# A change to a kernel

A Trainium2 kernel in raw Bass. Each change is traced through the code before it is run; then its result is given, and at the end why.

## The inputs

From the reference program:

~~~python
kernel_name = 'mk_conv_seq_d4_conv_nchw512_r2_d4b286'
~~~

The reference program's inputs, by name, type and shape:

~~~text
x: float32 [1, 256, 32, 32]
L0_conv_w_qkv: float32 [384, 256]
L0_conv_w_proj: float32 [256, 128]
L0_conv_b_proj: float32 [256]
L0_conv_pos_bias: float32 [1, 8, 16, 16]
L0_conv_gamma: float32 [256]
L0_conv_beta: float32 [256]
L1_conv_gn_gamma: float32 [256]
L1_conv_gn_beta: float32 [256]
L1_conv_wq: float32 [256, 256]
L1_conv_bq: float32 [256]
L1_conv_wk: float32 [256, 256]
L1_conv_bk: float32 [256]
L1_conv_wv: float32 [256, 256]
L1_conv_bv: float32 [256]
L1_conv_wo: float32 [256, 256]
L1_conv_bo: float32 [256]
L2_conv_gamma: float32 [256]
L2_conv_beta: float32 [256]
L2_conv_w_qkv: float32 [768, 256]
L2_conv_b_qkv: float32 [768]
L2_conv_w_proj: float32 [256, 256]
L2_conv_b_proj: float32 [256]
L3_conv_Wq: float32 [128, 256]
L3_conv_bq: float32 [128]
L3_conv_Wk: float32 [128, 256]
L3_conv_bk: float32 [128]
L3_conv_Wv: float32 [256, 256]
L3_conv_bv: float32 [256]
L3_conv_Ws: float32 [32, 256]
L3_conv_bs: float32 [32]
L3_conv_We: float32 [32, 256]
L3_conv_be: float32 [32]
~~~

## The kernel

This version passes the check below. Parts that the changes do not touch are left out, as marked.

~~~python
from contextlib import ExitStack
import concourse.bass as bass
from concourse import mybir
F32 = mybir.dt.float32
F32R = mybir.dt.float32r
ALU = mybir.AluOpType
ACT = mybir.ActivationFunctionType
AX = mybir.AxisListType
P = 128
C = 256
KC = C // P
N = 1024
HALF = 512
NH = 8
TILES = N // P
DP = 32
LAYERS = 3
HEAD_DIM = (16, 32, 32)
HEADS_B = 4
BLOCKS = 2 * NH // HEADS_B
UNITS_L = BLOCKS * HEADS_B
STEPS = UNITS_L * TILES
LEAD = 16
A_RING = 3
B_RING = 2
PAIRS = TILES // 2
E_SLOTS = 34
SUM_SLOTS = 16
SLOTS = 5
POS_ROWS = 4
ROWS_A = tuple(3 * d + (POS_ROWS if d == 16 else 0) for d in HEAD_DIM)
NORM_GROUP = 8
EPS_LN = 1e-5
EPS_GN = (None, 1e5, 1e-5)
L3_DIM = 32
L3_QKS = 128 + 128 + L3_DIM
L3_COLS = L3_QKS + C
L3_STACK = 3 * L3_DIM
RES = 16
W_COLS = (3 * 128 + C, 4 * C, 4 * C)
REC_PARTS = (8, 8, 2, 2)
REC_STEP = 62
def unit_of(j):
    b, u = j // HEADS_B, j % HEADS_B
    g, f = b // 2, b % 2
    return b, u, g, f, HEADS_B * g + u
def pair_step(b, k):
    return 32 * b + 28 + 8 * k if b < BLOCKS - 1 else min(32 * b + 28 + 2 * k, STEPS)
def slot_plan():
    free, done, plan, at = list(range(E_SLOTS)), 0, [], {}
    for s in range(STEPS):
        if not free:
            b, k = done // PAIRS, done % PAIRS
            free += [at[32 * b + 8 * u + t] for u in range(HEADS_B) for t in (2 * k, 2 * k + 1)]
            done += 1
        at[s] = free.pop(0)
        plan.append((at[s], done))
    return plan
def sum_plan():
    free, done, plan = list(range(SUM_SLOTS)), 0, {}
    for j in range(UNITS_L):
        for k in range(PAIRS):
            if not free:
                b, kk = done // PAIRS, done % PAIRS
                free += [plan[HEADS_B * b + u, kk][0] for u in range(HEADS_B)]
                done += 1
            plan[j, k] = (free.pop(0), done)
    return plan
def attention_chain(nc, x, w0, w1, w2, w3, pos_bias, cols, row3, out):
    ctx = ExitStack()
    with ctx:
        def sb(name, shape, dt=F32):
            return ctx.enter_context(nc.sbuf_tensor(name, shape, dt))
        def sem(name):
            return ctx.enter_context(nc.semaphore(name))
        X = sb("X", [P, KC, N])
        att = sb("att", [P, KC, N])
        XN = att
# ... lines 79 to 82 left out
        q_stack = sb("q_stack", [P, SLOTS, N], F32R)
        k_stack = sb("k_stack", [P, SLOTS, N], F32R)
        V = sb("V", [P, TILES, NH * DP])
        E = sb("E", [P, E_SLOTS, HALF])
        SUMS = sb("SUMS", [P, SUM_SLOTS, HALF])
        ones = sb("ones", [P, P])
# ... lines 89 to 93 left out
        W = [W0, W12, W12]
# ... lines 95 to 119 left out
        posH = SUMS[0:NH, 8:10, :].rearrange("p a n -> p (a n)")
        posL = SUMS[0:NH, 10:12, :].rearrange("p a n -> p (a n)")
        SQ = SUMS[:, 0:4, :].rearrange("p (c a) n -> p c (a n)", c=KC)
        XT = E[:, 0:5, :].rearrange("p a n -> p (a n)")[:, 0:TILES * (C + 1)].rearrange("p (t c) -> p t c", t=TILES)
        OUT = E[:, 8:12, :].rearrange("p (c a) n -> p c (a n)", c=KC)
        QK = V
        QK_prod = SUMS[:, 0:2, :].rearrange("p a (t d) -> p (a t) d", d=P)
        QS = att[:, 0, 0:TILES * L3_DIM].rearrange("p (t d) -> p t d", t=TILES)
# ... lines 128 to 133 left out
        S = ctx.enter_context(nc.psum_tensor("S", [P, 6, HALF], F32))
        A = S[:, 0:A_RING, :]
        B = S[:, A_RING:A_RING + B_RING, :]
        T = S[:, 5, :]
        PV = ctx.enter_context(nc.psum_tensor("PV", [P, HALF], F32))
        M = ctx.enter_context(nc.psum_tensor("M", [P, HALF], F32))
        B_PROJ, GAM, BET = [(0, 1), (12, 13), (24, 25)], [(2, 3), (14, 15), (26, 27)], [(4, 5), (16, 17), (28, 29)]
        BQ, BK, BV = [None, (6, 7), (18, 19)], [None, (8, 9), (20, 21)], [None, (10, 11), (22, 23)]
        BE = 30
        x_in, cols_in, w_in, w_v, w_o, pos_dma, row_in, out_dma = (
            [sem(f"x_in{i}") for i in range(2)], sem("cols_in"), [sem(f"w_in{l}") for l in range(4)], sem("w_v"),
            sem("w_o"), sem("pos_dma"), sem("row_in"), sem("out_dma"))
        const_set, ones_set, v_ones = sem("const_set"), sem("ones_set"), sem("v_ones")
        pool_chain, dve_chain = sem("pool_chain"), sem("dve_chain")
        pos_ready, pos_rows, one_rows_in = sem("pos_ready"), sem("pos_rows"), sem("one_rows_in")
        xn_ready = sem("xn_ready")
        proj_done, v_out, high_ready, split_ready = sem("proj_done"), sem("v_out"), sem("high_ready"), sem("split_ready")
        stack_dma = [sem(f"stack_dma{h}") for h in range(NH)]
        second_dma = [sem(f"second_dma{h}") for h in range(HEADS_B)]
        a_done, a_used = sem("a_done"), sem("a_used")
        negmax_ready, rows_done, rows_used = sem("negmax_ready"), sem("rows_done"), sem("rows_used")
        shift_dma = [sem(f"shift_dma{i}") for i in range(2)]
        b_done, e_ready = sem("b_done"), sem("e_ready")
        sum_ready, den_done, pv_done = sem("sum_ready"), sem("den_done"), sem("pv_done")
# ... lines 158 to 172 left out
        UNITS = [[("q", 0, 0), ("k", 0, 0), ("k", 0, 1), ("q", 0, 1), ("v", 0, 4), ("v", 4, 4)]]
# ... lines 174 to 179 left out
        def qk_count(l, n):
            return QK0[l] + sum(x[0] != "v" for x in UNITS[l][:n + 1])
        def v_count(l, n):
            return V0[l] + sum(x[0] == "v" for x in UNITS[l][:n + 1])
        EARLY = (6, 7, 7)
        LATE_PE = [{}] + 2 * [{-15: (7, 0), -13: (7, 1), -3: (8, 0), -1: (8, 1), 1: (9, 0), 3: (9, 1),
                               5: (10, 0), 7: (10, 1), 9: (11, 0), 11: (11, 1)}]
        LATE_ACT = [{}] + 2 * [{0: 8, 4: 9, 8: 10, 12: 11}]
        LATE_DVE = [{}] + 2 * [{2: 8, 6: 9, 10: 10, 14: 11}]
        def proj_bank(n):
            return (B[:, 0, :], B[:, 1, :], PV[:, :], M[:, :])[n] if n < 4 else (PV[:, :], M[:, :])[n % 2]
        def stack_dmas(l, h):
            return 6 + (POS_ROWS if l == 0 and h >= SLOTS else 0)
        def stack_count(l, h):
            return 16 * sum(stack_dmas(i, h) for i in range(l + 1))
        def second_count(l):
            return 16 * 3 * (l + 1)
        def slot_of(h):
            return h % SLOTS
        E_PLAN, SUM_PLAN = slot_plan(), sum_plan()
        PAIRS_L = BLOCKS * PAIRS
        SUMS_L = UNITS_L * PAIRS - 1
        def sum_count(l, j, k):
            return (l - 1) * SUMS_L + min(PAIRS * j + k + 1, SUMS_L)
        PAIR_AT = {}
        for b_ in range(BLOCKS):
            for k_ in range(PAIRS):
                PAIR_AT.setdefault(pair_step(b_, k_), []).append((b_, k_))
        REC_L = sum(REC_PARTS)
        def rec_count(l, b):
            return REC_L * l + sum(REC_PARTS[:b + 1])
        PV_OUTS, DEN_OUTS = (4, 3, 3), 3
        def pv_count(l, b):
            return sum(PV_OUTS[:l]) + b + 1
        p0 = 3 * HEAD_DIM[0]
        QKS_BANK, XT_BANK = (0, 2), (4, 5)
        KE_BANK = (1, 3)
        FINAL = (0, 2, 4, 5)
        UNIT_ORDER = (0, 2, 1, 3)
        QUARTER = HALF // 2
        block = ctx.enter_context(nc.Block())
        def head_row(l, h):
            return 16 * h if l == 0 else DP * (h % 4)
        def load_q(eng, l, h, cs, done):
            p, d, slot = head_row(l, h), HEAD_DIM[l], slot_of(h)
            for blk, src in ((0, qH), (1, qH), (2, qL)):
                eng.dma_start(q_stack[d * blk:d * (blk + 1), slot, cs].bitcast(F32),
                              src[p:p + d, cs].bitcast(F32)).then_inc(done, 16)
        def load_k(eng, l, h):
            p, d, slot = head_row(l, h), HEAD_DIM[l], slot_of(h)
            for blk, src in ((0, kH), (2, kH), (1, kL)):
                eng.dma_start(k_stack[d * blk:d * (blk + 1), slot, :].bitcast(F32),
                              src[p:p + d, :].bitcast(F32)).then_inc(stack_dma[h], 16)
        @block.sync
        def _(sp):
            sp.dma_start(W0[:, :, 0:2 * P], w0[:, :, 0:2 * P]).then_inc(w_in[0], 16)
            for half in range(2):
                sp.dma_start(X[:, :, HALF * half:HALF * (half + 1)],
                             x[:, :, HALF * half:HALF * (half + 1)].rearrange("c p n -> p c n")).then_inc(x_in[half], 16)
            sp.dma_start(W0[:, :, 2 * P:], w0[:, :, 2 * P:]).then_inc(w_v, 16)
            for part, src in enumerate((posH, posL)):
                sp.wait_ge(pos_ready, part + 1)
                for dst, r in ((q_stack, p0 + 2 + part), (k_stack, p0 + part)):
                    sp.dma_start(dst[r:r + 1, 0:SLOTS, :].bitcast(F32), src[0:SLOTS, :]).then_inc(pos_rows, 16)
            def shift_rows(l, j):
                m = UNITS_L * l + j
                _, _, _, f, h = unit_of(j)
                for r in range(2):
                    sp.wait_ge(rows_used, 2 * m + r + 1)
                    row = ROWS_A[l] + r
                    sp.dma_start(q_stack[row:row + 1, slot_of(h), HALF * f:HALF * (f + 1)].bitcast(F32)
                                 .rearrange("o (t c) -> o t c", t=4),
                                 mHL[:, m % 2, r, :].bitcast(F32)).then_inc(shift_dma[m % 2], 16)
            def load_pos(h):
                for part, src in enumerate((posH, posL)):
                    for dst, r in ((q_stack, p0 + 2 + part), (k_stack, p0 + part)):
                        sp.dma_start(dst[r:r + 1, slot_of(h), :].bitcast(F32), src[h:h + 1, :]).then_inc(stack_dma[h], 16)
            first, second, both = slice(0, HALF), slice(HALF, N), slice(0, N)
            for l in range(LAYERS):
                if l:
                    sp.wait_ge(b_done, STEPS * l)
                sp.wait_ge(split_ready, QK0[l] + 1)
                load_q(sp, l, 0, first, stack_dma[0])
# ... lines 263 to 278 left out
                if l == 0:
                    sp.dma_start(W12[:, :, :], w1).then_inc(w_in[1], 16)
                    sp.dma_start(bias3[:, :], row3.to_broadcast([P, L3_COLS])).then_inc(row_in, 16)
                if l == 1:
                    sp.dma_start(W3[:, :, :], w3).then_inc(w_in[3], 16)
# ... lines 284 to 287 left out
                for h in range(4, NH):
                    if h >= SLOTS:
                        sp.wait_ge(b_done, STEPS * l + 32 + TILES * (h - SLOTS + 1))
                        if l == 0:
                            load_pos(h)
# ... lines 293 to 300 left out
            for n in range(4):
                sp.wait_ge(fin_act if n % 2 else fin_dve, n // 2 + 1)
                sp.dma_start(out[n // 2, :, HALF * (n % 2):HALF * (n % 2 + 1)],
                             OUT[:, n // 2, HALF * (n % 2):HALF * (n % 2 + 1)]).then_inc(out_dma, 16)
            sp.wait_ge(out_dma, 64)
        @block.gpsimd
        def _(pool):
            pool.dma_start(pos_in[:, :, :], pos_bias[0]).then_inc(pos_dma, 16)
            pool.memset(ones[:, :], 1.0).then_inc(ones_set, 1)
            pool.wait_ge(ones_set, 1)
            for dst, r in ((q_stack, p0), (k_stack, p0 + 2), (k_stack, p0 + POS_ROWS), (k_stack, ROWS_A[1])):
                pool.dma_start(dst[r:r + 2, :, :].bitcast(F32), ones[0:2 * SLOTS * N // P, :]).then_inc(one_rows_in, 16)
            pool.memset(ident[:, :], 0.0).then_inc(pool_chain, 1)
            pool.memset(V[:, :, :], 1.0).then_inc(v_ones, 1)
            pool.memset(group_avg[:, :], 1.0 / NORM_GROUP).then_inc(pool_chain, 1)
            pool.memset(chan_avg[:, :], 1.0 / C).then_inc(const_set, 1)
            pool.memset(gather[:, :], 0.0).then_inc(pool_chain, 1)
            pool.memset(eps[:, 0:1], EPS_LN).then_inc(const_set, 1)
            pool.memset(eps[:, 1:2], EPS_GN[1]).then_inc(const_set, 1)
            pool.memset(eps[:, 2:3], EPS_GN[2]).then_inc(const_set, 1)
            pool.wait_ge(pool_chain, 3)
            pool.affine_select(out=ident[:, :], in_=ident[:, :], compare_op=ALU.not_equal, fill=1.0, base=0,
                               pattern=[[-1, P]], channel_multiplier=1).then_inc(const_set, 1)
            ga = group_avg[:, :].rearrange("p (g j) -> p g j", j=NORM_GROUP)
            pool.affine_select(out=ga, in_=ga, compare_op=ALU.is_ge, fill=0.0, base=0,
                               pattern=[[-NORM_GROUP, P // NORM_GROUP], [0, NORM_GROUP]],
                               channel_multiplier=1).then_inc(pool_chain, 1)
            pool.wait_ge(pool_chain, 4)
            pool.affine_select(out=ga, in_=ga, compare_op=ALU.is_ge, fill=0.0, base=NORM_GROUP - 1,
                               pattern=[[NORM_GROUP, P // NORM_GROUP], [0, NORM_GROUP]],
                               channel_multiplier=-1).then_inc(const_set, 1)
            gt = gather[:, :].rearrange("p (g j) -> p g j", j=DP)
            pool.affine_select(out=gt, in_=gt, compare_op=ALU.not_equal, fill=1.0, base=-DP // 2,
                               pattern=[[-DP, P // DP], [0, DP]], channel_multiplier=1).then_inc(const_set, 1)
            def normalise(l, b):
                g, f = b // 2, b % 2
                pool.wait_ge(rec_ready, rec_count(l, b))
                pool.tensor_tensor(att[:, g, HALF * f:HALF * (f + 1)], pv_sb[:, :], rec_sb[:, :],
                                   ALU.mult).then_inc(att_ready, 1)
            for l in range(LAYERS):
                if l == 0:
                    for b in range(BLOCKS - 1):
                        normalise(l, b)
                    continue
                for j in range(UNITS_L):
                    for k in range(PAIRS):
                        if j == UNITS_L - 1 and k == PAIRS - 1:
                            continue
                        s = TILES * j + 2 * k
                        slot, freed = SUM_PLAN[j, k]
                        pool.wait_ge(e_ready, STEPS * l + s + 2)
                        if freed:
                            pool.wait_ge(den_done, PAIRS_L * (l - 1) + freed)
                        pool.tensor_tensor(SUMS[:, slot, :], E[:, E_PLAN[s][0], :], E[:, E_PLAN[s + 1][0], :],
                                           ALU.add).then_inc(sum_ready, 1)
                    if j in (9, 13):
                        normalise(l, (j - 9) // 4)
                normalise(l, 2)
        @block.scalar
        def _(act):
            act.dma_start(col[:, :], cols).then_inc(cols_in, 16)
            def project_out(l, n):
                kind, c, half = UNITS[l][n]
                act.wait_ge(proj_done, UNIT0[l] + n + 1)
                src = proj_bank(n)
                if kind == "v":
                    t, tiles = c, half
                    if l == 0:
                        act.activation(V[:, t:t + tiles, :].rearrange("p t (h d) -> p t h d", d=DP)[:, :, :, 0:16],
                                       src.rearrange("p (t h d) -> p t h d", t=tiles, d=16),
                                       ACT.Copy).then_inc(v_out, 1)
                    else:
                        act.activation(V[:, t:t + tiles, :], src.rearrange("p (t d) -> p t d", t=tiles),
                                       ACT.Copy).then_inc(v_out, 1)
                    return
                high = (qH if kind == "q" else kH)[:, HALF * half:HALF * (half + 1)]
                if c:
                    for h in range(HEADS_B):
                        act.wait_ge(stack_dma[h], stack_count(l, h))
                        if kind == "q":
                            act.wait_ge(second_dma[h], second_count(l))
                scale = 0.25 if kind == "q" and l == 0 else 1.0
                bias = 0.0
                if l:
                    i = (BQ if kind == "q" else BK)[l][c]
                    bias = col[:, i:i + 1]
                act.activation(high, src, ACT.Identity, bias=bias, scale=scale).then_inc(high_ready, 1)
            def probabilities(l, s):
                v = STEPS * l + s
                slot, freed = E_PLAN[s]
                if freed:
                    act.wait_ge(pv_done, PAIRS_L * l + freed)
                act.wait_ge(b_done, v + 1)
                act.activation(E[:, slot, :], B[:, v % B_RING, :], ACT.Exp,
                               scale=1.0 if l == 0 else float(HEAD_DIM[l]) ** -0.5).then_inc(e_ready, 1)
            def numerators_out(l, b):
                act.wait_ge(pv_done, PAIRS_L * l + PAIRS * (b + 1))
                act.wait_ge(att_ready, (BLOCKS - 1) * l + min(b, BLOCKS - 1))
                act.activation(pv_sb[:, :], PV[:, :], ACT.Copy).then_inc(pv_out, 1)
            def denominators_out(l, b):
                if l == 0:
                    act.wait_ge(gathered, b + 1)
                else:
                    act.wait_ge(den_done, PAIRS_L * (l - 1) + PAIRS * (b + 1))
                if l + b:
                    act.wait_ge(rec_ready, rec_count(l, b - 1) if b else REC_L * l)
                act.activation(den_sb[:, :], M[:, :], ACT.Copy).then_inc(den_out, 1)
            for l in range(LAYERS):
                if l == 0:
# ... lines 410 to 426 left out
                    act.activation(spare[:, 1:2], eps[:, 0:1], ACT.Exp).then_inc(eps_read, 1)
                for n in range(8 if l else 6):
                    if l == 0 and n == 4:
                        act.wait_ge(v_ones, 1)
                    project_out(l, n)
                for s in range(STEPS):
                    probabilities(l, s)
                    if s in LATE_ACT[l]:
                        project_out(l, LATE_ACT[l][s])
                    if s >= 54 and (s - 54) % 32 == 0:
                        numerators_out(l, (s - 54) // 32)
                        if l:
                            denominators_out(l, (s - 54) // 32)
                    if l == 0 and s >= 60 and (s - 60) % 32 == 0:
                        denominators_out(l, (s - 60) // 32)
                if l == 0:
                    numerators_out(l, BLOCKS - 1)
                if l < 2:
                    if l == 0:
                        act.wait_ge(const_set, 7)
                    else:
                        act.wait_ge(eps_read, 2)
                    act.activation(spare[:, 0:1], eps[:, 0:1], ACT.Sqrt).then_inc(eps_read, 1)
            act.wait_ge(pv_done, PAIRS_L * LAYERS)
            act.wait_ge(sum_ready, SUMS_L * 2)
            act.wait_ge(den_done, PAIRS_L * 2)
            act.activation(XT[:, :, C:C + 1], ones[:, 0:TILES].rearrange("p (t o) -> p t o", o=1), ACT.Copy).then_inc(xt_used, 1)
            for t in range(TILES):
                act.wait_ge(xt_done, t + 1)
                act.activation(XT[:, t, 0:C], S[:, XT_BANK[t % 2], 0:C], ACT.Copy).then_inc(xt_used, 1)
            act.wait_ge(gate_sums, TILES)
            act.activation(gate[:, 1, :], gate[:, 0, :], ACT.Exp, scale=-1.0 / 128).then_inc(gate_exp, 1)
            def key_out(half):
                cs = slice(HALF * half, HALF * (half + 1))
                act.wait_ge(ke_done, half + 1)
                act.activation(Ke[:, cs], S[L3_DIM:2 * L3_DIM, KE_BANK[half], :], ACT.Identity,
                               bias=col[L3_DIM:2 * L3_DIM, BE:BE + 1]).then_inc(ke_used, 1)
                act.activation(ke_stack[:, cs], S[0:L3_STACK, KE_BANK[half], :], ACT.Identity,
                               bias=col[0:L3_STACK, BE:BE + 1]).then_inc(ke_used, 1)
# ... lines 466 to 471 left out
            for u in (1, 3):
                act.wait_ge(vo_done, u + 1)
                act.activation(OUT[:, u // 2, HALF:N], S[:, FINAL[u], :], ACT.Copy).then_inc(fin_act, 1)
        @block.vector
        def _(dve):
            chain = [0]
            def link(ins):
                chain[0] += 1
                ins.then_inc(dve_chain, 1)
                dve.wait_ge(dve_chain, chain[0])
            dve.wait_ge(pos_dma, 16)
            pv_rows = pos_v[:, :, :].rearrange("p (y two) x -> p y two x", two=2)
            link(dve.tensor_scalar(pos_t[:, 0:RES, :], pos_in[:, :, :], 0.25, None, ALU.mult))
            link(dve.tensor_scalar(pos_t[:, RES:2 * RES, :], pos_in[:, :, :], 0.75, None, ALU.mult))
            quarter, most = pos_t[:, 0:RES, :], pos_t[:, RES:2 * RES, :]
            link(dve.tensor_tensor(pv_rows[:, 1:RES, 0, :], most[:, 1:RES, :], quarter[:, 0:RES - 1, :], ALU.add))
            link(dve.tensor_tensor(pv_rows[:, 0:RES - 1, 1, :], most[:, 0:RES - 1, :], quarter[:, 1:RES, :], ALU.add))
            link(dve.tensor_copy(pv_rows[:, 0, 0, :], pos_in[:, 0, :]))
            link(dve.tensor_copy(pv_rows[:, RES - 1, 1, :], pos_in[:, RES - 1, :]))
            pos_x = pos.rearrange("p (y x two) -> p y x two", y=2 * RES, two=2)
# ... lines 492 to 497 left out
            link(dve.tensor_copy(pos_x[:, :, RES - 1, 1], pos_v[:, :, RES - 1]))
            dve.tensor_copy(posH.bitcast(F32R), pos).then_inc(pos_ready, 1)
            dve.wait_ge(pos_ready, 1)
            dve.tensor_tensor(posL.bitcast(F32R), pos, posH, ALU.subtract).then_inc(pos_ready, 1)
            dve.wait_ge(cols_in, 16)
            def split(l, n):
                kind, c, half = UNITS[l][n]
                high, low = (qH, qL) if kind == "q" else (kH, kL)
                cs = slice(HALF * half, HALF * (half + 1))
                if l == 0:
                    scalar, op = (0.25 if kind == "q" else 1.0), ALU.mult
                else:
                    i = (BQ if kind == "q" else BK)[l][c]
                    scalar, op = col[:, i:i + 1], ALU.add
                dve.wait_ge(high_ready, qk_count(l, n))
                dve.scalar_tensor_tensor(out=low[:, cs], in0=proj_bank(n), scalar=scalar, in1=high[:, cs].bitcast(F32),
                                         op0=op, op1=ALU.subtract).then_inc(split_ready, 1)
            def maxima(l, i):
                j, r = i // TILES, i % TILES
                m, n = UNITS_L * l + j, STEPS * l + i
                dve.wait_ge(a_done, n + 1)
                if r == 0 and m >= 2:
                    dve.wait_ge(negmax_ready, m - 1)
                at = 4 * (r % 2) + r // 2
                dve.tensor_reduce(max8[:, m % 2, at:at + 1], A[:, n % A_RING, :], AX.X, ALU.max,
                                  negate=True).then_inc(a_used, 1)
                if r == TILES - 1:
                    dve.wait_ge(a_used, n + 1)
                    if m >= 2:
                        dve.wait_ge(rows_done, m - 1)
                    dve.tensor_tensor(negmax[:, m % 2, :], max8[:, m % 2, 0:4], max8[:, m % 2, 4:8],
                                      ALU.min).then_inc(negmax_ready, 1)
            def max_rows(l, j):
                m = UNITS_L * l + j
                dve.wait_ge(rows_done, m + 1)
                if m >= 2:
                    dve.wait_ge(shift_dma[m % 2], 32 * (m // 2))
                dve.tensor_copy(mHL[:, m % 2, 0, :], T[0:4, 0:P]).then_inc(rows_used, 1)
                dve.wait_ge(rows_used, 2 * m + 1)
                dve.tensor_tensor(mHL[:, m % 2, 1, :], T[0:4, 0:P], mHL[:, m % 2, 0, :].bitcast(F32),
                                  ALU.subtract).then_inc(rows_used, 1)
            def reciprocals(l, b, part):
                wide = HALF // REC_PARTS[b]
                cs = slice(wide * part, wide * (part + 1))
                if part == 0:
                    dve.wait_ge(att_ready, (BLOCKS - 1) * l + min(b, BLOCKS - 1))
                    if b < BLOCKS - 1:
                        dve.wait_ge(den_out, DEN_OUTS * l + b + 1)
                    elif l == 0:
                        dve.wait_ge(gathered, BLOCKS)
                    else:
                        dve.wait_ge(den_done, PAIRS_L * l)
                    if b == 0 and l:
                        dve.wait_ge(att_tail, 2 * l)
                dve.reciprocal(rec_sb[:, cs], den_sb[:, cs] if b < BLOCKS - 1 else M[:, cs]).then_inc(rec_ready, 1)
            def last_block(l):
                for part in range(2):
                    reciprocals(l, BLOCKS - 1, part)
                    cs = slice(QUARTER * part, QUARTER * (part + 1))
                    dve.wait_ge(pv_done, PAIRS_L * (l + 1))
                    dve.wait_ge(rec_ready, REC_L * l + sum(REC_PARTS[:-1]) + part + 1)
                    dve.tensor_tensor(att[:, KC - 1, HALF + QUARTER * part:HALF + QUARTER * (part + 1)], PV[:, cs],
                                      rec_sb[:, cs], ALU.mult).then_inc(att_tail, 1)
# ... lines 561 to 579 left out
            def unit_stats(u):
                dve.bn_stats(stats[:, u // 2, u % 2, :],
                             X[:, u // 2, HALF * (u % 2):HALF * (u % 2 + 1)]).then_inc(stats_in, 1)
# ... lines 583 to 655 left out
            dve.wait_ge(parts_done, 1)
            dve.tensor_copy(G_parts, PV[:, 0:C + 1]).then_inc(parts_used, 1)
            def key_low(half):
                cs = slice(HALF * half, HALF * (half + 1))
                mid = slice(L3_DIM, 2 * L3_DIM)
                dve.wait_ge(ke_used, 2 * (half + 1))
                dve.tensor_tensor(ke_stack[mid, cs], Ke[:, cs], ke_stack[mid, cs].bitcast(F32),
                                  ALU.subtract).then_inc(ke_ready, 1)
# ... lines 664 to 667 left out
            dve.tensor_reduce(esum[:, 0, :], M[:, P:P + KC * L3_DIM].rearrange("p (c d) -> p c d", c=KC), AX.X, ALU.max,
                              negate=True).then_inc(max_ready, 1)
            key_low(0)
            dve.wait_ge(en_exp, 2)
# ... lines 672 to 686 left out
        def _(pe):
            def keep_warm(n):
                for _ in range(n):
                    pe.matmul(PV[:, 0:P], ones[:, :], ones[:, :], start=True, stop=True)
            def projection(l, n, chunks=range(2)):
                kind, c, half = UNITS[l][n]
                src = X if l == 0 else XN
                bank = proj_bank(n)
                if n >= 4 and 0 in chunks:
                    if UNITS[l][n - 2][0] == "v":
                        pe.wait_ge(v_out, v_count(l, n - 2))
                    else:
                        pe.wait_ge(split_ready, qk_count(l, n - 2))
                if kind == "v":
                    t, tiles = c, half
                    wide = HALF // tiles
                    for j in range(tiles):
                        if 2 * j // tiles not in chunks:
                            continue
                        for kc in range(KC):
                            mm = pe.matmul(bank[:, wide * j:wide * (j + 1)],
                                           src[:, kc, P * (t + j):P * (t + j + 1)],
                                           W[l][:, kc, 2 * wide:3 * wide], start=(kc == 0), stop=(kc == KC - 1))
                else:
                    wide = P if l == 0 else C
                    off = (0 if kind == "q" else wide) + P * c
                    for kc in chunks:
                        mm = pe.matmul(bank, W[l][:, kc, off:off + P],
                                       src[:, kc, HALF * half:HALF * (half + 1)],
                                       start=(kc == 0), stop=(kc == KC - 1))
                if 1 in chunks:
                    mm.then_inc(proj_done, 1)
            def scores_for_max(l, i):
                j, r = i // TILES, i % TILES
                _, _, g, f, h = unit_of(j)
                n, slot = STEPS * l + i, slot_of(h)
                if r == 0:
                    pe.wait_ge(stack_dma[h], stack_count(l, h))
                    if f and g == 0:
                        pe.wait_ge(second_dma[h], second_count(l))
                if n >= A_RING:
                    pe.wait_ge(a_used, n - A_RING + 1)
                q0, k0 = HALF * f + P * (r // 2), HALF * (r % 2)
                pe.matmul(A[:, n % A_RING, :], q_stack[0:ROWS_A[l], slot, q0:q0 + P],
                          k_stack[0:ROWS_A[l], slot, k0:k0 + HALF], start=True, stop=True).then_inc(a_done, 1)
            def transpose_max(l, j):
                m = UNITS_L * l + j
                pe.wait_ge(negmax_ready, m + 1)
                if m:
                    pe.wait_ge(rows_used, 2 * m)
                pe.transpose(T[0:4, 0:P], negmax[:, m % 2, :], ident[:, :]).then_inc(rows_done, 1)
            def scores(l, s):
                j, t = s // TILES, s % TILES
                _, _, _, f, h = unit_of(j)
                v, m, slot, rows = STEPS * l + s, UNITS_L * l + j, slot_of(h), ROWS_A[l] + 2
                if t == 0:
                    pe.wait_ge(shift_dma[m % 2], 32 * (m // 2 + 1))
                if v >= B_RING:
                    pe.wait_ge(e_ready, v - B_RING + 1)
                pe.matmul(B[:, v % B_RING, :], k_stack[0:rows, slot, P * t:P * (t + 1)],
                          q_stack[0:rows, slot, HALF * f:HALF * (f + 1)],
                          start=True, stop=True).then_inc(b_done, 1)
            def values(l, b, k):
                pe.wait_ge(e_ready, STEPS * l + 32 * b + 24 + 2 * k + 2)
                if k == 0 and b:
                    pe.wait_ge(pv_out, pv_count(l, b - 1))
                for t in (2 * k, 2 * k + 1):
                    for u in range(HEADS_B):
                        h = HEADS_B * (b // 2) + u
                        mm = pe.matmul(PV[DP * u:DP * (u + 1), :], V[:, t, DP * h:DP * (h + 1)],
                                       E[:, E_PLAN[32 * b + 8 * u + t][0], :], start=(t == 0), stop=(t == TILES - 1))
                mm.then_inc(pv_done, 1)
            def denominators(l, b, k):
                if k == 0 and b:
                    pe.wait_ge(den_out, DEN_OUTS * l + b)
                last = b == BLOCKS - 1 and k == PAIRS - 1
                pe.wait_ge(sum_ready, sum_count(l, 4 * b + 3, k))
                if last:
                    pe.wait_ge(e_ready, STEPS * (l + 1))
                groups = [(u, SUMS[:, SUM_PLAN[HEADS_B * b + u, k][0], :]) for u in range(HEADS_B - (1 if last else 0))]
                if last:
                    groups += [(HEADS_B - 1, E[:, E_PLAN[STEPS - 2 + i][0], :]) for i in range(2)]
                for i, (u, rhs) in enumerate(groups):
                    mm = pe.matmul(M[DP * u:DP * (u + 1), :], ones[:, 0:DP], rhs, start=(k == 0),
                                   stop=(k == PAIRS - 1 and not (last and i == HEADS_B - 1)))
                mm.then_inc(den_done, 1)
            def gather_sums(b):
                pe.wait_ge(pv_out, b + 1)
                if b:
                    pe.wait_ge(den_out, b)
                pe.matmul(M[:, :], gather[:, :], pv_sb[:, :], start=True, stop=True).then_inc(gathered, 1)
            pe.wait_ge(ones_set, 1)
            keep_warm(18)
            for l in range(LAYERS):
# ... lines 781 to 783 left out
                else:
                    keep_warm(14)
                    pe.wait_ge(stat_ready, 3 * l - 1)
                    pe.matmul(M[:, 2:4], group_avg[:, :], mv[:, :, 0], start=True, stop=True).then_inc(stat_done, 1)
                    keep_warm(3)
                    pe.wait_ge(stat_ready, 3 * l)
                    pe.matmul(M[:, 4:6], group_avg[:, :], gsmall[:, 3, :], start=True, stop=True).then_inc(stat_done, 1)
                    keep_warm(6)
                    pe.wait_ge(xn_ready, 4 * (l - 1) + 2)
                for n in range(EARLY[l]):
                    if n == 2:
                        if l:
                            pe.wait_ge(xn_ready, 4 * l)
                        else:
                            pe.wait_ge(x_in[1], 16)
                    if n == 4 and l == 0:
                        pe.wait_ge(w_v, 16)
                    projection(l, n)
                if l == 0:
                    pe.wait_ge(const_set, 7)
                    pe.wait_ge(one_rows_in, 64)
                    pe.wait_ge(pos_rows, 16 * 4)
                for s in range(-LEAD, STEPS):
                    if s + LEAD < STEPS:
                        scores_for_max(l, s + LEAD)
                    if -6 <= s < STEPS - 6 and (s + 6) % TILES == 0:
                        transpose_max(l, (s + 6) // TILES)
                    if s >= 0:
                        if s == 0:
                            pe.wait_ge(split_ready, QK0[l] + 2)
                        scores(l, s)
                    if s in LATE_PE[l]:
                        n, chunk = LATE_PE[l][s]
                        projection(l, n, (chunk,))
                    for b, k in PAIR_AT.get(s, ()):
                        values(l, b, k)
                        if l:
                            denominators(l, b, k)
                    if l == 0 and s >= 57 and (s - 57) % 32 == 0:
                        gather_sums((s - 57) // 32)
                for b, k in PAIR_AT[STEPS]:
                    if l:
                        denominators(l, b, k)
                    values(l, b, k)
                if l == 0:
                    gather_sums(BLOCKS - 1)
                wo = (W_COLS[l] - C)
                if l == 2:
                    pe.wait_ge(w_o, 16)
                pe.wait_ge(e_ready, STEPS * (l + 1))
                pe.wait_ge(a_used, STEPS * (l + 1))
                for kc in range(KC):
                    if l and kc:
                        pe.wait_ge(rec_ready, REC_L * (l + 1))
                        for c in range(KC):
                            for k in range(KC):
                                mm = pe.matmul(M[:, c:c + 1], W[l][:, k, wo + P * c:wo + P * (c + 1)],
                                               col[:, BV[l][k]:BV[l][k] + 1], start=(k == 0), stop=(k == KC - 1))
                        mm.then_inc(vb_done, 1)
                    pe.wait_ge(att_ready, 3 * l + 2 + kc)
                    for i, u in enumerate(UNIT_ORDER):
# ... lines 845 to 849 left out
                        if kc == KC - 1:
                            mm.then_inc(out_done, 1)
                if l == 0:
                    for half in range(2):
                        pe.wait_ge(x_ready, 2 * (half + 1))
                        for kc in range(KC):
                            mm = pe.matmul(S[:, 4 + half, :], chan_avg[:, :], X[:, kc, HALF * half:HALF * (half + 1)],
                                           start=(kc == 0), stop=(kc == KC - 1))
                        mm.then_inc(ln_done, 1)
                    for t in range(TILES):
                        if t % 4 == 0:
                            pe.wait_ge(sq_ready, 2 + 2 * (t // 4))
                        for kc in range(KC):
                            mm = pe.matmul(M[:, 8 + t:9 + t], SQ[:, kc, P * t:P * (t + 1)], chan_avg[:, 0:1],
                                           start=(kc == 0), stop=(kc == KC - 1))
                    mm.then_inc(ln_done, 1)
                    pe.wait_ge(rstd_ready, 1)
                    for t in range(TILES):
                        mm = pe.matmul(S[:, t // 4, P * (t % 4):P * (t % 4 + 1)],
                                       rstd8[:, 1, t:t + 1].to_broadcast([P, P]), ident[:, :], start=True, stop=True)
                        if t % 4 == 3:
                            mm.then_inc(ln_done, 1)
            def keys(half, kc):
                mm = pe.matmul(S[0:L3_STACK, KE_BANK[half], :], W3[:, kc, L3_COLS:L3_COLS + L3_STACK],
                               X[:, kc, HALF * half:HALF * (half + 1)], start=(kc == 0), stop=(kc == KC - 1))
                if kc == KC - 1:
                    mm.then_inc(ke_done, 1)
            def residual(u):
                pe.matmul(S[:, FINAL[u], :], ident[:, :], X[:, u // 2, HALF * (u % 2):HALF * (u % 2 + 1)],
                          start=True, stop=False)
            pe.wait_ge(w_in[3], 16)
            for t in range(TILES):
# ... lines 882 to 886 left out
                for kc in range(KC):
                    mm = pe.matmul(S[:, QKS_BANK[b], 0:L3_QKS], X[:, kc, P * t:P * (t + 1)], W3[:, kc, 0:L3_QKS],
                                   start=(kc == 0), stop=(kc == KC - 1))
                mm.then_inc(t_done, 1)
                if t >= 2:
                    pe.wait_ge(xt_used, t)
                for kc in range(KC):
                    mm = pe.transpose(S[:, XT_BANK[b], P * kc:P * (kc + 1)], X[:, kc, P * t:P * (t + 1)], ident[:, :])
                mm.then_inc(xt_done, 1)
            for kc in range(KC):
                keys(0, kc)
# ... lines 898 to 937 left out
def kernel(**inputs):
# ... lines 939 to 942 left out
    def chunks(w):
        return np.ascontiguousarray(w.reshape(KC, P, -1).transpose(1, 0, 2))
# ... lines 945 to 958 left out
    cols[0:L3_STACK, 30] = np.tile(g["L3_conv_be"], 3)
# ... lines 960 to 963 left out
    args = [nc.dram_tensor(n, a.shape, mybir.dt.from_np(a.dtype), kind="ExternalInput").ap() for n, a in arrays.items()]
    out = nc.dram_tensor("out_dram", (KC, P, N), F32, kind="ExternalOutput").ap()
# ... lines 966 to 969 left out
~~~

## The check

Each version is built for the chip and then run in the instruction-level simulator with its race detector on. The run must end, and the outputs must be finite and agree with the reference within bounds. A version can fail by a data race, a semaphore race, a deadlock, NaN or inf, wrong values, a read of memory that it has not written, or a refusal by the build. The simulator fills memory that was never written with NaN and refuses most reads of bytes that still belong to an earlier tile. The race detector takes semaphore waits and drains, with what follows from them, as order. Queue order serves between TensorE's matmuls and transposes, except in the row-tile case below; on another engine it does not order a compute instruction's write after an earlier compute instruction's read, whatever the distance. It also counts as data races, when nothing orders them, two engines on one PSUM bank and 32-partition quadrant, reads included; two matmuls from different row tiles of one tiling mode into one bank and quadrant; and two Pool instructions in which different Q7 cores both read or both write the same 16 partitions, the cores being counted from each operand's start partition. A wait on an engine's compute instruction covers its earlier compute instructions. Most reads of SBUF or PSUM bytes last written under another tensor's name are refused, padding included.

## Change 1, to the kernel above

~~~diff
--- before.py
+++ after.py
@@ -28,7 +28,7 @@
 SUM_SLOTS = 16
 SLOTS = 5
 POS_ROWS = 4
-ROWS_A = tuple(3 * d + (POS_ROWS if d == 16 else 0) for d in HEAD_DIM)
+SHIFT_ROW = P - 2
 NORM_GROUP = 8
 EPS_LN = 1e-5
 EPS_GN = (None, 1e5, 1e-5)
@@ -39,13 +39,13 @@
 RES = 16
 W_COLS = (3 * 128 + C, 4 * C, 4 * C)
 REC_PARTS = (8, 8, 2, 2)
-REC_STEP = 62
+REC_STEP = 64
+SUMS_STEP = 28
+LAST_STEP = STEPS - 5
 def unit_of(j):
     b, u = j // HEADS_B, j % HEADS_B
     g, f = b // 2, b % 2
     return b, u, g, f, HEADS_B * g + u
-def pair_step(b, k):
-    return 32 * b + 28 + 8 * k if b < BLOCKS - 1 else min(32 * b + 28 + 2 * k, STEPS)
 def slot_plan():
     free, done, plan, at = list(range(E_SLOTS)), 0, [], {}
     for s in range(STEPS):
@@ -143,7 +143,7 @@
         x_in, cols_in, w_in, w_v, w_o, pos_dma, row_in, out_dma = (
             [sem(f"x_in{i}") for i in range(2)], sem("cols_in"), [sem(f"w_in{l}") for l in range(4)], sem("w_v"),
             sem("w_o"), sem("pos_dma"), sem("row_in"), sem("out_dma"))
-        const_set, ones_set, v_ones = sem("const_set"), sem("ones_set"), sem("v_ones")
+        const_set, ones_set, v_ones, stacks_clear = sem("const_set"), sem("ones_set"), sem("v_ones"), sem("stacks_clear")
         pool_chain, dve_chain = sem("pool_chain"), sem("dve_chain")
         pos_ready, pos_rows, one_rows_in = sem("pos_ready"), sem("pos_rows"), sem("one_rows_in")
         xn_ready = sem("xn_ready")
@@ -201,10 +201,6 @@
         SUMS_L = UNITS_L * PAIRS - 1
         def sum_count(l, j, k):
             return (l - 1) * SUMS_L + min(PAIRS * j + k + 1, SUMS_L)
-        PAIR_AT = {}
-        for b_ in range(BLOCKS):
-            for k_ in range(PAIRS):
-                PAIR_AT.setdefault(pair_step(b_, k_), []).append((b_, k_))
         REC_L = sum(REC_PARTS)
         def rec_count(l, b):
             return REC_L * l + sum(REC_PARTS[:b + 1])
@@ -237,16 +233,13 @@
                 sp.dma_start(X[:, :, HALF * half:HALF * (half + 1)],
                              x[:, :, HALF * half:HALF * (half + 1)].rearrange("c p n -> p c n")).then_inc(x_in[half], 16)
             sp.dma_start(W0[:, :, 2 * P:], w0[:, :, 2 * P:]).then_inc(w_v, 16)
-            for part, src in enumerate((posH, posL)):
-                sp.wait_ge(pos_ready, part + 1)
-                for dst, r in ((q_stack, p0 + 2 + part), (k_stack, p0 + part)):
-                    sp.dma_start(dst[r:r + 1, 0:SLOTS, :].bitcast(F32), src[0:SLOTS, :]).then_inc(pos_rows, 16)
+            sp.wait_ge(stacks_clear, 3)
             def shift_rows(l, j):
                 m = UNITS_L * l + j
                 _, _, _, f, h = unit_of(j)
                 for r in range(2):
                     sp.wait_ge(rows_used, 2 * m + r + 1)
-                    row = ROWS_A[l] + r
+                    row = SHIFT_ROW + r
                     sp.dma_start(q_stack[row:row + 1, slot_of(h), HALF * f:HALF * (f + 1)].bitcast(F32)
                                  .rearrange("o (t c) -> o t c", t=4),
                                  mHL[:, m % 2, r, :].bitcast(F32)).then_inc(shift_dma[m % 2], 16)
@@ -307,8 +300,10 @@
         def _(pool):
             pool.dma_start(pos_in[:, :, :], pos_bias[0]).then_inc(pos_dma, 16)
             pool.memset(ones[:, :], 1.0).then_inc(ones_set, 1)
+            pool.memset(k_stack[:, :, :].bitcast(F32), 0.0).then_inc(stacks_clear, 1)
             pool.wait_ge(ones_set, 1)
-            for dst, r in ((q_stack, p0), (k_stack, p0 + 2), (k_stack, p0 + POS_ROWS), (k_stack, ROWS_A[1])):
+            pool.wait_ge(stacks_clear, 3)
+            for dst, r in ((q_stack, p0), (k_stack, p0 + 2), (k_stack, SHIFT_ROW)):
                 pool.dma_start(dst[r:r + 2, :, :].bitcast(F32), ones[0:2 * SLOTS * N // P, :]).then_inc(one_rows_in, 16)
             pool.memset(ident[:, :], 0.0).then_inc(pool_chain, 1)
             pool.memset(V[:, :, :], 1.0).then_inc(v_ones, 1)
@@ -332,6 +327,10 @@
             gt = gather[:, :].rearrange("p (g j) -> p g j", j=DP)
             pool.affine_select(out=gt, in_=gt, compare_op=ALU.not_equal, fill=1.0, base=-DP // 2,
                                pattern=[[-DP, P // DP], [0, DP]], channel_multiplier=1).then_inc(const_set, 1)
+            for part, src in enumerate((posH, posL)):
+                pool.wait_ge(pos_ready, part + 1)
+                for dst, r in ((q_stack, p0 + 2 + part), (k_stack, p0 + part)):
+                    pool.dma_start(dst[r:r + 1, 0:SLOTS, :].bitcast(F32), src[0:SLOTS, :]).then_inc(pos_rows, 16)
             def normalise(l, b):
                 g, f = b // 2, b % 2
                 pool.wait_ge(rec_ready, rec_count(l, b))
@@ -359,6 +358,10 @@
         @block.scalar
         def _(act):
             act.dma_start(col[:, :], cols).then_inc(cols_in, 16)
+            act.wait_ge(ones_set, 1)
+            act.activation(q_stack[:, 2:SLOTS, :],
+                           ones[:, 0:1].to_broadcast([P, (SLOTS - 2) * N]).rearrange("p (h n) -> p h n", n=N),
+                           ACT.Copy, scale=0.0).then_inc(stacks_clear, 1)
             def project_out(l, n):
                 kind, c, half = UNITS[l][n]
                 act.wait_ge(proj_done, UNIT0[l] + n + 1)
@@ -388,8 +391,10 @@
             def probabilities(l, s):
                 v = STEPS * l + s
                 slot, freed = E_PLAN[s]
-                if freed:
-                    act.wait_ge(pv_done, PAIRS_L * l + freed)
+                if freed and l == 0:
+                    act.wait_ge(pv_done, freed)
+                elif freed:
+                    act.wait_ge(den_done, PAIRS_L * (l - 1) + freed)
                 act.wait_ge(b_done, v + 1)
                 act.activation(E[:, slot, :], B[:, v % B_RING, :], ACT.Exp,
                                scale=1.0 if l == 0 else float(HEAD_DIM[l]) ** -0.5).then_inc(e_ready, 1)
@@ -433,12 +438,11 @@
                     probabilities(l, s)
                     if s in LATE_ACT[l]:
                         project_out(l, LATE_ACT[l][s])
-                    if s >= 54 and (s - 54) % 32 == 0:
-                        numerators_out(l, (s - 54) // 32)
-                        if l:
-                            denominators_out(l, (s - 54) // 32)
-                    if l == 0 and s >= 60 and (s - 60) % 32 == 0:
-                        denominators_out(l, (s - 60) // 32)
+                    if s >= 57 and (s - 57) % 32 == 0:
+                        numerators_out(l, (s - 57) // 32)
+                    den_step = 59 if l else 62
+                    if s >= den_step and (s - den_step) % 32 == 0:
+                        denominators_out(l, (s - den_step) // 32)
                 if l == 0:
                     numerators_out(l, BLOCKS - 1)
                 if l < 2:
@@ -479,6 +483,7 @@
                 chain[0] += 1
                 ins.then_inc(dve_chain, 1)
                 dve.wait_ge(dve_chain, chain[0])
+            dve.memset(q_stack[:, 0:2, :].bitcast(F32), 0.0).then_inc(stacks_clear, 1)
             dve.wait_ge(pos_dma, 16)
             pv_rows = pos_v[:, :, :].rearrange("p (y two) x -> p y two x", two=2)
             link(dve.tensor_scalar(pos_t[:, 0:RES, :], pos_in[:, :, :], 0.25, None, ALU.mult))
@@ -727,8 +732,8 @@
                 if n >= A_RING:
                     pe.wait_ge(a_used, n - A_RING + 1)
                 q0, k0 = HALF * f + P * (r // 2), HALF * (r % 2)
-                pe.matmul(A[:, n % A_RING, :], q_stack[0:ROWS_A[l], slot, q0:q0 + P],
-                          k_stack[0:ROWS_A[l], slot, k0:k0 + HALF], start=True, stop=True).then_inc(a_done, 1)
+                pe.matmul(A[:, n % A_RING, :], q_stack[0:SHIFT_ROW, slot, q0:q0 + P],
+                          k_stack[0:SHIFT_ROW, slot, k0:k0 + HALF], start=True, stop=True).then_inc(a_done, 1)
             def transpose_max(l, j):
                 m = UNITS_L * l + j
                 pe.wait_ge(negmax_ready, m + 1)
@@ -738,24 +743,24 @@
             def scores(l, s):
                 j, t = s // TILES, s % TILES
                 _, _, _, f, h = unit_of(j)
-                v, m, slot, rows = STEPS * l + s, UNITS_L * l + j, slot_of(h), ROWS_A[l] + 2
+                v, m, slot = STEPS * l + s, UNITS_L * l + j, slot_of(h)
                 if t == 0:
                     pe.wait_ge(shift_dma[m % 2], 32 * (m // 2 + 1))
                 if v >= B_RING:
                     pe.wait_ge(e_ready, v - B_RING + 1)
-                pe.matmul(B[:, v % B_RING, :], k_stack[0:rows, slot, P * t:P * (t + 1)],
-                          q_stack[0:rows, slot, HALF * f:HALF * (f + 1)],
+                pe.matmul(B[:, v % B_RING, :], k_stack[:, slot, P * t:P * (t + 1)],
+                          q_stack[:, slot, HALF * f:HALF * (f + 1)],
                           start=True, stop=True).then_inc(b_done, 1)
-            def values(l, b, k):
-                pe.wait_ge(e_ready, STEPS * l + 32 * b + 24 + 2 * k + 2)
-                if k == 0 and b:
+            def values(l, b, t):
+                pe.wait_ge(e_ready, STEPS * l + 32 * b + 24 + t + 1)
+                if t == 0 and b:
                     pe.wait_ge(pv_out, pv_count(l, b - 1))
-                for t in (2 * k, 2 * k + 1):
-                    for u in range(HEADS_B):
-                        h = HEADS_B * (b // 2) + u
-                        mm = pe.matmul(PV[DP * u:DP * (u + 1), :], V[:, t, DP * h:DP * (h + 1)],
-                                       E[:, E_PLAN[32 * b + 8 * u + t][0], :], start=(t == 0), stop=(t == TILES - 1))
-                mm.then_inc(pv_done, 1)
+                for u in range(HEADS_B):
+                    h = HEADS_B * (b // 2) + u
+                    mm = pe.matmul(PV[DP * u:DP * (u + 1), :], V[:, t, DP * h:DP * (h + 1)],
+                                   E[:, E_PLAN[32 * b + 8 * u + t][0], :], start=(t == 0), stop=(t == TILES - 1))
+                if t % 2:
+                    mm.then_inc(pv_done, 1)
             def denominators(l, b, k):
                 if k == 0 and b:
                     pe.wait_ge(den_out, DEN_OUTS * l + b)
@@ -815,16 +820,24 @@
                     if s in LATE_PE[l]:
                         n, chunk = LATE_PE[l][s]
                         projection(l, n, (chunk,))
-                    for b, k in PAIR_AT.get(s, ()):
-                        values(l, b, k)
-                        if l:
+                    b, k, phase = (s - SUMS_STEP) // 32, (s - SUMS_STEP) % 32 // 8, (s - SUMS_STEP) % 8
+                    if 0 <= b < BLOCKS - 1:
+                        if phase == 0:
+                            values(l, b, 2 * k)
+                        if phase == 3:
+                            values(l, b, 2 * k + 1)
+                        if phase == 5 and l:
                             denominators(l, b, k)
-                    if l == 0 and s >= 57 and (s - 57) % 32 == 0:
-                        gather_sums((s - 57) // 32)
-                for b, k in PAIR_AT[STEPS]:
+                    if s >= LAST_STEP:
+                        values(l, BLOCKS - 1, s - LAST_STEP)
+                        if s == LAST_STEP + 3 and l:
+                            denominators(l, BLOCKS - 1, 0)
+                    if l == 0 and s >= 60 and (s - 60) % 32 == 0:
+                        gather_sums((s - 60) // 32)
+                for t in range(5, TILES):
                     if l:
-                        denominators(l, b, k)
-                    values(l, b, k)
+                        denominators(l, BLOCKS - 1, t - 4)
+                    values(l, BLOCKS - 1, t)
                 if l == 0:
                     gather_sums(BLOCKS - 1)
                 wo = (W_COLS[l] - C)
~~~

### Trace

1. The diff in order, without judgement.
- Constants: `ROWS_A` is replaced by `SHIFT_ROW = P - 2` = 126. `REC_STEP` goes 62 to 64. `SUMS_STEP = 28` and `LAST_STEP = STEPS - 5` = 123 are new. `pair_step` and `PAIR_AT` go.
- New semaphore `stacks_clear`.
- SP: the four `pos_rows` DMAs leave; `sp.wait_ge(stacks_clear, 3)` enters; shift rows move to q_stack rows 126 and 127.
- Pool: a memset of k_stack, a wait on `stacks_clear`, a shorter tuple of ones DMAs, and the `pos_rows` DMAs after the constants.
- ACT: clears q_stack slots 2 to 4; E slot waits in layers 1 and 2 use `den_done`; numerators leave at 57, denominators at 59 or 62.
- DVE: a memset of q_stack slots 0 and 1.
- PE: 126-row and 128-row matmuls, `values` per tile t, a new schedule of values, denominators and gathers.

2. Who writes rows that the wider matmuls now read? In layer 0, d = 16: `load_q` and `load_k` fill rows 0 to 47, rows 48 to 51 hold position and ones, 126 and 127 the shift. Rows 52 to 125 must be finite. `pool.memset(k_stack[:, :, :].bitcast(F32), 0.0)`, `dve.memset(q_stack[:, 0:2, :]...)` and the ACT copy over `q_stack[:, 2:SLOTS, :]` cover all five slots of both. In layers 1 and 2 rows 0 to 95 are loaded and 96 to 125 stay zero. The written bytes close this.

3. Are the clears legal and ordered? All are SBUF writes. ACT reads `ones[:, 0:1]` after `act.wait_ge(ones_set, 1)`, and scale 0.0 on 1.0 gives 0. Output and input are both [P, 3, 1024]. The three clears touch disjoint bytes and add one each; the waits ask for 3, the full total, so no subset meets them. SP passes `sp.wait_ge(stacks_clear, 3)` before its later stack loads, and Pool passes the same wait before its row DMAs. No race here.

4. Can the clears wait in a circle? Pool signals `ones_set` and its own clear before it waits. DVE's memset comes first on its printed queue, with no wait. ACT waits only on `ones_set`. Count 3 is reached.

5. Position rows: Pool waits `pos_ready` 1 and 2, which DVE gives after `pos_dma`, itself started as Pool's first instruction. Four DMAs add 64 to `pos_rows`. PE asks `pe.wait_ge(pos_rows, 16 * 4)` = 64. That count agrees.

6. Ones rows. Before, the loop ran over four pairs: `(q_stack, p0), (k_stack, p0 + 2), (k_stack, p0 + POS_ROWS), (k_stack, ROWS_A[1])`. Each DMA ends in `.then_inc(one_rows_in, 16)`, so the semaphore reached 4 × 16 = 64. After, the tuple is `(q_stack, p0), (k_stack, p0 + 2), (k_stack, SHIFT_ROW)`: three DMAs, 3 × 16 = 48. The Trainium skill's DMA page says that a DMA's increment of 16 is the full count of its completion, so no further increment follows from these three.

7. Who waits on that count? PE in layer 0, after the early projections and before the s loop: `pe.wait_ge(const_set, 7)`, then `pe.wait_ge(one_rows_in, 64)`. The diff does not touch this line; the nearest PE hunk starts at `if s in LATE_PE[l]:`. Could a fourth increment exist elsewhere? The diff adds none, and no other printed line increments `one_rows_in`. The moved position DMAs increment `pos_rows`. With the printed increments the value stops at 48 and the wait for 64 is never met.

8. What hangs behind it? PE never reaches `scores_for_max(0, 0)`, so `a_done` stays 0 and `dve.wait_ge(a_done, n + 1)` in `maxima` blocks at its first trip. `b_done` stays 0, so ACT stops in `probabilities(0, 0)` at `act.wait_ge(b_done, v + 1)`. Pool stops in `normalise(0, 0)` at `rec_ready`. No printed line of any engine raises `one_rows_in` later. The output DMAs on SP are never reached.

9. Remaining places: E slots in layers 1 and 2. Slot reuse at s = 34 + 8i needs pair i. PE issues values at 28 + 8i and 31 + 8i, denominators at 33 + 8i. For i = 0 that is step 33 against exp 34; for i = 11, step 121 against exp 122. `denominators` waits `sum_ready` for the pair, so `den_done` covers Pool's reads of E as well as the earlier values matmuls. Scores 33 + 8i need exps only up to 31 + 8i, so no circle forms here.

10. The last block: steps 123 to 127 run t = 0 to 4, denominators 0 at step 126; the tail runs t = 5, 6, 7 with denominators 1, 2, 3. Values t = 7 waits `e_ready` STEPS × l + 128, exact. `pv_done` still gains four per block, from odd t.

11. PV reuse: numerators leave at ACT step 57 + 32b, after values t = 7 at PE step 28 + 24 + 3 = 55 + 32b. The next block's t = 0 at 60 + 32b waits `pv_out`. In layer 0 `gather_sums` at 60 + 32b precedes ACT's 62 + 32b. These close.

12. `REC_STEP`: 64 + 64 = 128 for b = 2 lies at the end of STEPS, but the DVE loop that uses it is left out, so nothing is concluded from it.

13. Ranking: the `one_rows_in` count is certain on every schedule and is met before the first score. The stack clears, slot waits and new schedule show no earlier race or bad read. The forecast is that PE waits for 64 with 48 delivered, and the run stops in a deadlock.

Verdict before the run: it deadlocks (chance of passing: 4 in 100).

### Result

The version deadlocked.

~~~text
DeadlockException: Deadlock detected!
simulate(): machine quiescent with 41 timeline(s) still parked — deadlock:
  core 0 I-2199: parked on SemWait { wait: SyncWait { sync_type: semaphore, id: 138, ant_name: Some("a_done"), wait_mode: sem_ge_imm, wait_value: Some(1), wait_reg: None }, receive_overhead_ns: 7 }
  core 0 I-3786: parked on SemWait { wait: SyncWait { sync_type: semaphore, id: 120, ant_name: Some("one_rows_in"), wait_mode: sem_ge_imm, wait_value: Some(64), wait_reg: None }, receive_overhead_ns: 12 }
  core 0 I-513: parked on SemWait { wait: SyncWait { sync_type: semaphore, id: 153, ant_name: Some("rec_ready"), wait_mode: sem_ge_imm, wait_value: Some(8), wait_reg: None }, receive_overhead_ns: 35 }
[cut]
~~~

## Trying a fix

Steps 6 and 7 found it. I-3786 is the tensor engine's one_rows_in wait for 64, against 3 × 16 = 48 delivered; a_done at 1 and rec_ready at 8 are parked behind it, as step 8 has it. The message is cut after three waits.

~~~diff
--- before.py
+++ after.py
@@ -807,5 +807,5 @@
                 if l == 0:
                     pe.wait_ge(const_set, 7)
-                    pe.wait_ge(one_rows_in, 64)
+                    pe.wait_ge(one_rows_in, 48)
                     pe.wait_ge(pos_rows, 16 * 4)
                 for s in range(-LEAD, STEPS):
~~~

With 48 the wait asks for the full increments of all three ones DMAs, so it passes and still covers every ones row; Pool issued them after stacks_clear reached 3, so the clears are covered too. The printed schedule of values, denominators and slots shows no circle. The risk is a second fault that the early stop hid, chiefly REC_STEP = 64 in a left-out DVE loop, where block 2 would start at 128. It weighs moderately. Chance of passing: 82 in 100.

The patched version passed the check.

The run confirms that 48 is the count that the three DMAs deliver, 16 short of the old wait for 64, and that no second fault stops the patched version in the simulator, so the risk the forecast named with `REC_STEP` = 64 did not appear; that part guessed at a left-out DVE loop. The patch cures the fault: the wait still covers all three ones DMAs, and no overlap or part of the change is given up. The patched version was not run on a chip.

## Why change 1 failed

The deciding rule is arithmetic in the code: a wait must not exceed the sum of the increments that can reach it. The Trainium skill's DMA page adds that a completed DMA contributes its 16, and that only the full count means the data has landed. Before the change, the fourth ones DMA, to `(k_stack, ROWS_A[1])`, brought the sum up to the wait. A chip would hang as well, because no instruction raises the semaphore further (not run).

The trace in hindsight. Steps 6 and 7 decided it, and step 8 also holds.

Step 11 is false for one block: "The next block's t = 0 at 60 + 32b" gives 124 for b = 2, but `values(l, BLOCKS - 1, s - LAST_STEP)` starts at `LAST_STEP` = 123. Its conclusion stands, since the numerators of block 2 leave at ACT step 57 + 64 = 121.

Step 12 rightly concluded nothing from the left-out DVE loop. The patched version keeps the new clears, slot waits, `REC_STEP` and schedule, and the check raised no objection to them.

To carry over. When a change removes an entry from a loop of DMAs that share a completion semaphore, recount the increments and compare the total with every wait on that semaphore, including waits on other engines that the diff leaves untouched.
